# A change to a kernel

A Trainium2 kernel in raw Bass. Each change is traced through the code before it is run; then its result is given, and at the end why.

## The inputs

From the reference program:

~~~python
kernel_name = 'mk_seq_preln_d1_jaxref_r8_23dd58'
~~~

The reference program's inputs, by name, type and shape:

~~~text
L0_attn_hidden: float32 [8, 512, 128]
L0_attn_w_norm_in: float32 [128]
L0_attn_w_in_proj: float32 [128, 1544]
L0_attn_conv_w: float32 [256, 1, 4]
L0_attn_conv_b: float32 [256]
L0_attn_w_dt: float32 [8, 256]
L0_attn_b_dt: float32 [256]
L0_attn_A_log: float32 [8]
L0_attn_D: float32 [8]
L0_attn_w_norm_out: float32 [256]
L0_attn_w_out_proj: float32 [256, 128]
L0_ffn_gate_w: float32 [128, 4]
L0_ffn_gate_b: float32 [4]
L0_ffn_sw1: float32 [2, 128, 512]
L0_ffn_sb1: float32 [2, 512]
L0_ffn_sw2: float32 [2, 512, 128]
L0_ffn_sb2: float32 [2, 128]
L0_ffn_rw1: float32 [4, 128, 512]
L0_ffn_rb1: float32 [4, 512]
L0_ffn_rw2: float32 [4, 512, 128]
L0_ffn_rb2: float32 [4, 128]
~~~

## The kernel

This version passes the check below. Parts that the changes do not touch are left out, as marked.

~~~python
from contextlib import ExitStack
import numpy as np
import concourse.bass as bass
from concourse import mybir
ALU = mybir.AluOpType
ACT = mybir.ActivationFunctionType
AX_X = mybir.AxisListType.X
F32 = mybir.dt.float32
F32R = mybir.dt.float32r
BF16 = mybir.dt.bfloat16
P = 128
NCH = 4
SEQ = NCH * P
DI = 256
NB = DI // P
NH = 8
NP = NH // 2
HD = DI // NH
NS = 64
NG = 6
NE = 4
NF = 4
NBLK = NG * NF
TAPS = 4
RING = 3
LAG = 2
CHUNKS_FROM = 12
LATE = 4
LN_EPS = 1e-5
RMS_EPS = float(np.finfo(np.float32).eps)
CLAMP = 30.0
MASKED = -1e30
Z0, DT0, X0, B0, C0, WCOLS = 0, 256, 512, 768, 1280, 1792
def nth(s, per, k):
    if isinstance(s, int) and s * per + k <= 0:
        return None
    return s * per + k
def is_seq(s, n):
    return isinstance(s, int) and s == n
def build(nc, a, out):
# ... lines 41 to 43 left out
    with ExitStack() as ctx:
        def sb(name, shape, dt=F32):
            return ctx.enter_context(nc.sbuf_tensor(name, shape, dt))
        def sem(name):
            return ctx.enter_context(nc.semaphore(name))
        bank = [ctx.enter_context(nc.psum_tensor(f"bank{i}", [P, 512], F32)) for i in range(8)]
        HID = bank[0:2]
        FOUT = bank[2]
        TR = bank[3]
        MAIN = bank[4:8]
        TR_BF = TR[:, 0:256].bitcast(BF16)
# ... lines 55 to 66 left out
        BT = sb("BT", [P, NP, SEQ])
        CT = sb("CT", [P, NP, SEQ])
# ... lines 69 to 75 left out
        b2r = cols[:, 26:30]
        conv_b = cols[:, 30:32]
        wn_in = cols[:, 32:33]
        wn_out = cols[:, 33:35]
        b2sh = sb("b2sh", [P, 1])
        b2sum = sb("b2sum", [P, 1])
        conv_w = sb("conv_w", [P, NB, TAPS])
        w_dt = sb("w_dt", [NH, DI])
        wdtT = sb("wdtT", [NH, P])
# ... lines 85 to 98 left out
        def late_part(n):
            used[0] += n
            return late[:, used[0] - n:used[0]]
        w1h = sb("w1h", [P, NG, 512], F32R)
        w1l = sb("w1l", [P, NG, 512], F32R)
        w2h = sb("w2h", [P, NG, NF, P], F32R)
        w2l = sb("w2l", [P, NG, NF, P], F32R)
        x_in = sb("x_in", [P, NCH, P])
        st1 = sb("st1", [P, NCH, 6])
        mv1 = sb("mv1", [P, NCH, 2])
        v1 = sb("v1", [P, 2, NCH])
        rs1 = sb("rs1", [P, 2, NCH])
        one_rs = sb("one_rs", [P, NCH])
        mean_rs = sb("mean_rs", [P, NCH])
        hn = sb("hn", [P, NCH, P])
        xr = sb("xr", [P, NCH, P])
        hTh = sb("hTh", [P, SEQ], F32R)
        hTl = sb("hTl", [P, SEQ], F32R)
        xpad = sb("xpad", [P, NB, TAPS - 1 + SEQ])
        cv = sb("cv", [P, NB, SEQ])
        xs = sb("xs", [P, NCH, DI])
        sz = sb("sz", [P, NCH, DI])
        dtv = sb("dtv", [P, NCH, DI])
        sp = sb("sp", [P, NCH, DI])
        dsum = sb("dsum", [P, NCH * NH])
        dta = sb("dta", [P, NCH * NH])
        ecs = sb("ecs", [P, NCH, NH])
        tdx = sb("tdx", [P, NCH, NP])
        rem1 = sb("rem1", [P, NCH, NH])
        rem2 = sb("rem2", [P, NCH, NH])
        lparts = sb("lparts", [P, NCH, 3, NH], BF16)
        lT = sb("lT", [3 * NH, SEQ], BF16)
        btok = sb("btok", [P, NP * P])
        decay = sb("decay", [P, 2, NP, P])
        mg = sb("mg", [P, 2, NP, P])
        xw = sb("xw", [P, NP, 2, HD])
        xd = sb("xd", [P, DI])
        state = sb("state", [P, NP, 2 * HD])
        state_m = sb("state_m", [P, NP, 2 * HD])
        yt = sb("yt", [P, DI])
        yz = sb("yz", [P, DI])
# ... lines 140 to 142 left out
        rstd = sb("rstd", [P, NCH])
        yT = sb("yT", [P, NB, SEQ])
        x1 = late_part(NCH * P).rearrange("p (c d) -> p c d", c=NCH)
        st2 = sb("st2", [P, NCH, 6])
# ... lines 147 to 150 left out
        fn = late_part(NCH * P).rearrange("p (c d) -> p c d", c=NCH)
        fTh = sb("fTh", [P, SEQ], F32R)
        fTl = sb("fTl", [P, SEQ], F32R)
        lg = sb("lg", [P, NCH, NE])
        gmax = sb("gmax", [P, NCH])
# ... lines 156 to 164 left out
        gparts = sb("gparts", [P, NCH, 3, NE], BF16)
        gT = sb("gT", [3 * NE, SEQ], BF16)
        wbc = late_part(NE * SEQ).rearrange("p (e t) -> p e t", e=NE)
        act_f = late_part(RING * SEQ).rearrange("p (r t) -> p r t", r=RING)
        act_h = sb("act_h", [P, RING, SEQ], F32R)
        act_l = sb("act_l", [P, RING, SEQ], F32R)
        acc = late_part(SEQ)
        term = late_part(SEQ)
        out_t = late_part(NCH * P).rearrange("p (c d) -> p c d", c=NCH)
        def f(ap):
            return ap.bitcast(F32)
# ... lines 176 to 179 left out
        fh_set, fl_set = sem("fh_set"), sem("fl_set")
        x_loaded = sem("x_loaded")
        ln1_stats = sem("ln1_stats")
        ln1_mv = sem("ln1_mv")
        ln1_v = sem("ln1_v")
        ln1_rs = sem("ln1_rs")
        hn_ready = sem("hn_ready")
        hnT_psum = sem("hnT_psum")
        hTh_ready = sem("hTh_ready")
        hTl_ready = sem("hTl_ready")
        xr_scales = sem("xr_scales")
        xr_ready = sem("xr_ready")
        proj_psum = sem("proj_psum")
        xpad_ready = sem("xpad_ready")
        sz_ready = sem("sz_ready")
        dtv_ready = sem("dtv_ready")
        b_ready = sem("b_ready")
        c_ready = sem("c_ready")
        c2_ready = sem("c2_ready")
        conv_step = sem("conv_step")
        xtok_psum = sem("xtok_psum")
        xs_ready = sem("xs_ready")
        dt_clamped = sem("dt_clamped")
        dt_exp = sem("dt_exp")
        dt_log = sem("dt_log")
        dt_steps = sem("dt_steps")
        lcs_psum = sem("lcs_psum")
        ecs_ready = sem("ecs_ready")
        lpart_steps = sem("lpart_steps")
        lT_psum = sem("lT_psum")
        lT_ready = sem("lT_ready")
        seg_psum = sem("seg_psum")
        decay_ready = sem("decay_ready")
        btok_psum = sem("btok_psum")
        btok_ready = sem("btok_ready")
        g_psum = sem("g_psum")
        mg_ready = sem("mg_ready")
        xw_ready = sem("xw_ready")
        xd_ready = sem("xd_ready")
        y_psum = sem("y_psum")
        s_psum = sem("s_psum")
# ... lines 221 to 260 left out
        def bodies(eng, body):
            body(0, None, None)
            body(1, 0, None)
            body(2, 1, 0)
            with eng.Fori(3, n_seq - 1) as s:
                body(s, s - 1, s - 2)
            body(n_seq - 1, n_seq - 2, n_seq - 3)
            body(None, n_seq - 1, n_seq - 2)
            body(None, None, n_seq - 1)
        def block_at(i, prev, older):
            q, b = (older, NBLK - LATE + i) if i < LATE else (prev, i - LATE)
            return None if q is None or i < 0 else (q, b)
        def at(k):
            return slice(k * P, (k + 1) * P)
        @block.sync
        def _(sp_eng):
            src = [a["sb1"].rearrange("n (b p) -> (n b) p", p=P), a["rb1"].rearrange("n (b p) -> (n b) p", p=P),
                   a["sb2"], a["rb2"], a["conv_b"].rearrange("(b p) -> b p", p=P),
                   a["w_norm_in"].rearrange("(b p) -> b p", p=P), a["w_norm_out"].rearrange("(b p) -> b p", p=P)]
            sp_eng.dma_start(x_in[:], x_dram[0]).then_inc(x_loaded, 16)
# ... lines 281 to 290 left out
            sp_eng.dma_start(gw[:], a["gate_w"]).then_inc(small_in, 16)
            sp_eng.dma_start(conv_w[:], a["conv_w"].rearrange("(b p) one k -> p b (one k)", p=P)).then_inc(small_in, 16)
            sp_eng.dma_start(w_out_raw[:], a["w_out_proj"].rearrange("(b p) o -> p b o", p=P)).then_inc(small_in, 16)
            sp_eng.dma_start(wf_raw[:, 0, 0:2, :], a["sw1"].rearrange("n d f -> d n f")).then_inc(wf_in, 16)
# ... lines 295 to 299 left out
            def body(s, prev, older):
                if s is not None and not is_seq(s, n_seq - 1):
                    sp_eng.wait_ge(xr_ready, nth(s, 4, 4))
                    sp_eng.dma_start(x_in[:], x_dram[s + 1]).then_inc(x_loaded, 16)
                if older is not None:
                    sp_eng.wait_ge(out_ready, nth(older, 1, 1))
                    sp_eng.dma_start(out_dram[older], out_t).then_inc(out_stored, 16)
# ... lines 307 to 309 left out
        def _(pe):
            mm = nc.tensor.matmul
            def split(dst, stat_h, stat_l, mov_h, mov_l):
                mm(dst, stat_h, mov_l, start=True, stop=False)
                mm(dst, stat_l, mov_h, start=False, stop=False)
                return mm(dst, stat_h, mov_h, start=False, stop=True)
# ... lines 316 to 322 left out
            def proj(s, j):
                dst = MAIN[j % 4]
                pe.wait_ge(hTl_ready, nth(s, 1, 1))
                if is_seq(s, 0) and j in (0, 2):
                    pe.wait_ge(weights_set, 1 + j // 2)
                if j == 0 and (v := nth(s, 4, 0)) is not None:
                    pe.wait_ge(yz_ready, v)
                if j == 1 and (v := nth(s, 8, 0)) is not None:
                    pe.wait_ge(decay_ready, v)
                if j == 2 and (v := nth(s, 4, 0)) is not None:
                    pe.wait_ge(x1_ready, v)
                if j in (4, 5):
                    pe.wait_ge(xpad_ready, nth(s, 2, j - 3))
                if j in (6, 7, 8, 9):
                    pe.wait_ge(dtv_ready, nth(s, 4, j - 5))
                if j >= 10:
                    dst = MAIN[j - 10]
                    last, k = ((b_ready, 3), (b_ready, 4), (xs_ready, 1), (xs_ready, 2))[j - 10]
                    pe.wait_ge(last, nth(s, 2 if last is xs_ready else 4, k))
                if j < 2:
                    ins = split(dst[:], wh[:, X0 + j * P:X0 + (j + 1) * P], wl[:, X0 + j * P:X0 + (j + 1) * P], hTh[:], hTl[:])
                elif j < 6:
                    c = j - 2
                    ins = split(dst[:], hTh[:, at(c)], hTl[:, at(c)], wh[:, 0:512], wl[:, 0:512])
                else:
                    k = B0 + (j - 6) * P
                    ins = split(dst[:], wh[:, k:k + P], wl[:, k:k + P], hTh[:], hTl[:])
                ins.then_inc(proj_psum, 1)
            def x_tokens(s, i):
                pe.wait_ge(b_ready, nth(s, 4, i + 1))
                if i == 0:
                    pe.wait_ge(conv_step, nth(s, 8, 8))
                for j in range(2):
                    for b in range(NB):
                        ins = nc.tensor.transpose(MAIN[2 + i][:, at(2 * j + b)], cv[:, b, at(2 * i + j)], ident[:])
                ins.then_inc(xtok_psum, 1)
            def lcs(s, prev, older):
                if older is not None:
                    pe.wait_ge(out_ready, nth(older, 1, 1))
                elif prev is not None:
                    pe.wait_ge(gate_logits, nth(prev, 3, 1))
                if is_seq(s, 0):
                    pe.wait_ge(tables_set, 14)
                pe.wait_ge(dt_steps, nth(s, 3, 3))
                mm(TR[:, 0:32], upto[:], dta[:], start=True, stop=True)
                mm(TR[:, 32:64], ones[:], dta[:], start=True, stop=True).then_inc(lcs_psum, 1)
            def l_transposes(s):
                pe.wait_ge(ecs_ready, nth(s, 3, 3))
                pe.wait_ge(lpart_steps, nth(s, 5, 5))
                for c in range(NCH):
                    ins = nc.tensor.transpose(TR_BF[0:3 * NH, at(c)], lparts[:, c, :, :].rearrange("p a h -> p (a h)"), ident_bf[:])
                ins.then_inc(lT_psum, 1)
# ... lines 375 to 442 left out
            def out_projection(s):
# ... lines 444 to 448 left out
                ins.then_inc(o_psum, 1)
            def f_transposes(s, prev):
                pe.wait_ge(yT_ready, nth(prev, 4, 4))
                for c in range(NCH):
                    pe.wait_ge(fn_ready, nth(prev, 4, c + 1))
                    ins = nc.tensor.transpose(TR[:, at(c)], fn[:, c, :], ident[:])
                ins.then_inc(fT_psum, 1)
            def gate(prev):
                pe.wait_ge(fTl_ready, nth(prev, 1, 1))
                for c in range(NCH):
                    ins = split(TR[:, c * NE:(c + 1) * NE], fTh[:, at(c)], fTl[:, at(c)], gwh[:], gwl[:])
                ins.then_inc(gate_psum, 1)
# ... lines 461 to 475 left out
            def first(prev, b):
                if is_seq(prev, 0) and b == 0:
                    pe.wait_ge(fl_set, 2)
                g, k = divmod(b, NF)
                if (v := nth(prev, NBLK, b - 1)) is not None:
                    pe.wait_ge(act_ready, v)
                if b == 0:
                    pe.wait_ge(fTl_ready, nth(prev, 1, 1))
                split(HID[b % 2][:], w1h[:, g, at(k)], w1l[:, g, at(k)], fTh[:], fTl[:]).then_inc(hid_psum, 1)
            def second(prev, b):
                g, k = divmod(b, NF)
                begins = b in (0, 8, 12, 16, 20)
                ends = b in (7, 11, 15, 19, 23)
                if b == 0:
                    if (v := nth(prev, 4, 0)) is not None:
                        pe.wait_ge(term_ready, v)
                if b == 8:
                    pe.wait_ge(shared_ready, nth(prev, 1, 1))
                if b in (12, 16, 20):
                    pe.wait_ge(term_ready, nth(prev, 4, b // 4 - 2))
                r = b % RING
                pe.wait_ge(act_l_ready, nth(prev, NBLK, b + 1))
                mm(FOUT[:], w2h[:, g, k, :], act_l[:, r, :], start=begins, stop=False)
                mm(FOUT[:], w2l[:, g, k, :], act_h[:, r, :], start=False, stop=False)
                mm(FOUT[:], w2h[:, g, k, :], act_h[:, r, :], start=False, stop=ends).then_inc(second_done, 1)
            def out_transposes(prev, older):
                if prev is not None:
                    pe.wait_ge(gate_logits, nth(prev, 3, 1))
                else:
                    pe.wait_ge(fTl_ready, nth(older, 1, 1))
                pe.wait_ge(acc_ready, nth(older, 4, 4))
                for c in range(NCH):
                    ins = nc.tensor.transpose(TR[:, at(c)], acc[:, at(c)], ident[:])
                ins.then_inc(outT_psum, 1)
            def scan_part(s, prev, older, i):
                if i == 0:
                    proj(s, 0)
                    proj(s, 1)
                if i == 2:
                    proj(s, 2)
                    proj(s, 3)
                if i == 3:
                    proj(s, 4)
                if i == 4:
                    proj(s, 5)
                    proj(s, 6)
                    proj(s, 7)
                if i in (5, 6):
                    proj(s, i + 3)
                    x_tokens(s, i - 5)
                if i == 7:
                    proj(s, 10)
                    proj(s, 11)
                if i in (8, 9):
                    proj(s, i + 4)
                if i == 9:
                    lcs(s, prev, older)
                if i == 10:
                    l_transposes(s)
                if i >= CHUNKS_FROM:
                    c, step = divmod(i - CHUNKS_FROM, 3)
                    if step == 0:
                        segments(s, c)
                        if c < NCH - 1:
                            b_tokens(s, c)
                    if step == 1:
                        if c > 0:
                            y_transposes(s, c - 1)
                        gram(s, c, prev)
                    if step == 2:
                        if c == NCH - 1 and not is_seq(s, n_seq - 1):
                            hn_transposes(s + 1)
                        y_product(s, c)
            def body(s, prev, older):
                for i in range(NBLK):
                    if prev is not None:
                        if i == 4:
                            f_transposes(s, prev)
                        if i == 5:
                            gate(prev)
                    if s is not None and i != CHUNKS_FROM:
                        scan_part(s, prev, older, i)
                    if prev is not None:
                        if i == 10:
                            g_transposes(s, prev)
                        if i in (11, 12):
                            weight_rows(s, prev, 2 * i - 22)
                            weight_rows(s, prev, 2 * i - 21)
                    if s is not None and i == CHUNKS_FROM:
                        scan_part(s, prev, older, i)
                    if older is not None and i == 7:
                        out_transposes(prev, older)
                    if new := block_at(i, prev, older):
                        first(*new)
                    if old := block_at(i - LAG, prev, older):
                        second(*old)
                if prev is not None:
                    second(prev, NBLK - LATE - 2)
                if s is not None:
                    y_transposes(s, NCH - 1)
                if prev is not None:
                    second(prev, NBLK - LATE - 1)
                if s is not None:
                    out_projection(s)
            pe.wait_ge(tables_set, 1)
            pe.wait_ge(rows_in, 7 * 16)
            nc.tensor.transpose(MAIN[0][:, 0:35], rows[:], ident[0:35, 0:35]).then_inc(cols_psum, 1)
            hn_transposes(0)
            pe.wait_ge(w_scaled, 1)
            nc.tensor.transpose(MAIN[1][0:NH, 0:P], w_raw[:, 1536:1544], ident[:]).then_inc(wdtT_psum, 1)
            pe.wait_ge(wdtT_set, 1)
            pe.wait_ge(wdt_in, 16)
            mm(MAIN[2][:, 0:DI], wdtT[:], w_dt[:], start=True, stop=True).then_inc(wdt_psum, 1)
            bodies(pe, body)
        @block.scalar
        def _(act):
            nc.scalar.preload_act_table_set("natural_log_exp_and_others")
            def ffn_high(k):
                if k == 0:
                    act.wait_ge(wf_in, 4 * 16)
                    nc.scalar.copy(w1h[:], wf_raw[:, 0]).then_inc(fh_set, 1)
                else:
                    nc.scalar.copy(w2h[:].rearrange("p n b o -> p (n b o)"), wf_raw[:, 1].rearrange("p n f -> p (n f)"))\
                        .then_inc(fh_set, 1)
            def hT(s):
                act.wait_ge(hnT_psum, nth(s, 1, 1))
                nc.scalar.copy(hTh[:], TR[:]).then_inc(hTh_ready, 1)
            def x_copy(s, b):
                act.wait_ge(proj_psum, nth(s, 14, b + 1))
                nc.scalar.copy(xpad[:, b, TAPS - 1:], MAIN[b][:]).then_inc(xpad_ready, 1)
            def fT(prev):
                act.wait_ge(fT_psum, nth(prev, 1, 1))
                nc.scalar.copy(fTh[:], TR[:]).then_inc(fTh_ready, 1)
            def silu_z(s, c):
                act.wait_ge(proj_psum, nth(s, 14, c + 3))
                nc.scalar.activation(sz[:, c, :], MAIN[(c + 2) % 4][:, 0:DI], ACT.Silu).then_inc(sz_ready, 1)
            def b_copy(s, b):
                act.wait_ge(proj_psum, nth(s, 14, b + 7))
                nc.scalar.copy(BT[:, b, :], MAIN[(b + 2) % 4][:]).then_inc(b_ready, 1)
            def c_copy(s, b):
                act.wait_ge(proj_psum, nth(s, 14, b + 11))
                nc.scalar.copy(CT[:, b, :], MAIN[b][:]).then_inc(c2_ready, 1)
            def silu_x(s, i):
                act.wait_ge(xtok_psum, nth(s, 2, i + 1))
                nc.scalar.activation(xs[:, 2 * i:2 * i + 2, :].rearrange("p c d -> p (c d)"), MAIN[2 + i][:], ACT.Silu)\
                    .then_inc(xs_ready, 1)
            def softplus(s):
                act.wait_ge(dt_clamped, nth(s, 1, 1))
                nc.scalar.activation(sp[:], sp[:], ACT.Exp).then_inc(dt_exp, 1)
                act.wait_ge(dt_exp, nth(s, 1, 1))
                nc.scalar.activation(sp[:], sp[:], ACT.Ln, bias=1.0).then_inc(dt_log, 1)
            def gate_exps(prev):
                act.wait_ge(gate_logits, nth(prev, 3, 3))
                nc.scalar.activation(gexp[:], lg[:], ACT.Exp).then_inc(gate_exp, 1)
            def chunk_decays(s):
                act.wait_ge(lcs_psum, nth(s, 1, 1))
                nc.scalar.activation(ecs[:].rearrange("p c h -> p (c h)"), TR[:, 0:32], ACT.Exp).then_inc(ecs_ready, 1)
                tot = TR[:, 32:64].rearrange("p (c n t) -> p c n t", n=NP, t=2)
                for t in range(2):
                    q = slice(64 * t, 64 * t + 64)
                    nc.scalar.activation(tdx[q, :, :], tot[q, :, :, t], ACT.Exp).then_inc(ecs_ready, 1)
            def weight_copy(prev, e):
                act.wait_ge(wbc_psum, nth(prev, 4, e + 1))
                nc.scalar.copy(wbc[:, e, :], MAIN[3 - e % 2][:]).then_inc(wbc_ready, 1)
# ... lines 640 to 647 left out
            def keep_x1(prev, older):
                if older is not None:
                    act.wait_ge(out_ready, nth(older, 1, 1))
                act.wait_ge(x1_ready, nth(prev, 4, 4))
                nc.scalar.copy(x1_kept[:], x1).then_inc(x1_kept_ready, 1)
# ... lines 653 to 672 left out
                act.wait_ge(yT_psum, nth(s, 4, c + 1))
                nc.scalar.copy(yT[:, :, at(c)], TR[:, 0:DI].rearrange("p (b t) -> p b t", t=P)).then_inc(yT_ready, 1)
            def scan_part(s, i):
                if i == 0:
                    x_copy(s, 0)
                    x_copy(s, 1)
                if i == 2:
                    nc.scalar.preload_act_table_set("silu_and_others")
                    silu_z(s, 0)
                    silu_z(s, 1)
                if i in (3, 4):
                    silu_z(s, i - 1)
                if i == 4:
                    b_copy(s, 0)
                    b_copy(s, 1)
                if i in (5, 6):
                    b_copy(s, i - 3)
                    silu_x(s, i - 5)
                if i in (8, 9):
                    c_copy(s, i - 6)
                if i == 9:
                    if is_seq(s, 0):
                        ffn_high(0)
                    chunk_decays(s)
                if i >= CHUNKS_FROM:
                    c, step = divmod(i - CHUNKS_FROM, 3)
                    if step == 0:
                        decays(s, c)
                    if step == 1 and c > 0:
                        y_out(s, c - 1)
                    if step == 2 and c == NCH - 1 and not is_seq(s, n_seq - 1):
                        hT(s + 1)
            def body(s, prev, older):
                for i in range(NBLK):
                    if prev is not None and i == 4:
                        fT(prev)
                    if prev is not None and i in (11, 12):
                        weight_copy(prev, 2 * i - 22)
                        weight_copy(prev, 2 * i - 21)
                    if s is not None:
                        scan_part(s, i)
                    if is_seq(s, 0) and i == 14:
                        ffn_high(1)
                    if prev is not None and i == 9:
                        keep_x1(prev, older)
                    if new := block_at(i, prev, older):
                        relu(*new)
                    if s is not None and i == 6:
                        nc.scalar.preload_act_table_set("natural_log_exp_and_others")
                    if prev is not None and i == 6:
                        gate_exps(prev)
                    if s is not None and i == 6:
                        softplus(s)
                    if prev is not None and i == 7 + LATE + LAG:
                        shared_out(prev)
                if s is not None:
                    y_out(s, NCH - 1)
# ... lines 730 to 743 left out
        def _(dve):
            v_ = nc.vector
            def split_small():
                dve.wait_ge(a_set, 1)
                v_.tensor_scalar(a_neg[:], a_exp[:], -1.0 / HD, None, ALU.mult).then_inc(a_set, 1)
                v_.tensor_copy(gwh[:], gw[:]).then_inc(a_set, 1)
                dve.wait_ge(a_set, 3)
                v_.tensor_tensor(gwl[:], gw[:], f(gwh[:]), ALU.subtract).then_inc(a_set, 1)
                for b in range(NB):
                    v_.tensor_scalar(w_out[:, b, :], w_out_raw[:, b, :], wn_out[:, b:b + 1], None, ALU.mult).then_inc(a_set, 1)
                dve.wait_ge(a_set, 6)
            def norm1(s):
# ... lines 756 to 762 left out
                dve.wait_ge(ln1_mv, nth(s, 4, 4))
                v_.tensor_scalar(v1[:, 0, :], mv1[:, :, 1], LN_EPS, None, ALU.add).then_inc(ln1_v, 1)
                v_.tensor_scalar(v1[:, 1, :], mv1[:, :, 1], 1.0 + RMS_EPS, LN_EPS * RMS_EPS, ALU.mult, ALU.add).then_inc(ln1_v, 1)
            def norm1_apply(s):
                dve.wait_ge(ln1_rs, nth(s, 1, 1))
                if (v := nth(s, 1, 0)) is not None:
                    dve.wait_ge(hnT_psum, v)
                for c in range(NCH):
                    v_.tensor_scalar(hn[:, c, :], x_in[:, c, :], mv1[:, c, 0:1], rs1[:, 1, c:c + 1], ALU.subtract, ALU.mult)\
                        .then_inc(hn_ready, 1)
            def residual(s):
                v_.tensor_scalar(one_rs[:], rs1[:, 0, :], 1.0, None, ALU.add).then_inc(xr_scales, 1)
                v_.tensor_tensor(mean_rs[:], mv1[:, :, 0], rs1[:, 0, :], ALU.mult).then_inc(xr_scales, 1)
                dve.wait_ge(xr_scales, nth(s, 2, 2))
                for c in range(NCH):
                    v_.tensor_scalar(xr[:, c, :], x_in[:, c, :], one_rs[:, c:c + 1], mean_rs[:, c:c + 1], ALU.mult, ALU.subtract)\
                        .then_inc(xr_ready, 1)
            def hT_low(s):
                dve.wait_ge(hTh_ready, nth(s, 1, 1))
                v_.tensor_tensor(hTl[:], TR[:], f(hTh[:]), ALU.subtract).then_inc(hTl_ready, 1)
            def conv(s, b):
                dve.wait_ge(xpad_ready, nth(s, 2, b + 1))
                v_.tensor_scalar(cv[:, b, :], xpad[:, b, 0:SEQ], conv_w[:, b, 0:1], conv_b[:, b:b + 1], ALU.mult, ALU.add)\
                    .then_inc(conv_step, 1)
                for k in range(1, TAPS):
                    dve.wait_ge(conv_step, nth(s, 8, 4 * b + k))
                    v_.scalar_tensor_tensor(cv[:, b, :], xpad[:, b, k:k + SEQ], conv_w[:, b, k:k + 1], cv[:, b, :],
                                            ALU.mult, ALU.add).then_inc(conv_step, 1)
            def dt_add(s, c):
                dve.wait_ge(sz_ready, nth(s, 4, c + 1))
                v_.tensor_tensor(dtv[:, c, :], MAIN[(c + 2) % 4][:, DI:2 * DI], b_dt[:], ALU.add).then_inc(dtv_ready, 1)
            def dt_clamp(s):
                dve.wait_ge(dtv_ready, nth(s, 4, 4))
                v_.tensor_scalar(sp[:], dtv[:], CLAMP, None, ALU.min).then_inc(dt_clamped, 1)
            def dt_decay(s):
                dve.wait_ge(dt_log, nth(s, 1, 1))
                v_.tensor_tensor(dtv[:], dtv[:], sp[:], ALU.max).then_inc(dt_steps, 1)
                dve.wait_ge(dt_steps, nth(s, 3, 1))
                v_.tensor_reduce(dsum[:], dtv[:].rearrange("p c (h d) -> p (c h) d", d=HD), AX_X, ALU.add).then_inc(dt_steps, 1)
                dve.wait_ge(dt_steps, nth(s, 3, 2))
                v_.tensor_tensor(dta[:].rearrange("p (c h) -> p c h", h=NH), dsum[:].rearrange("p (c h) -> p c h", h=NH),
                                 a_neg[:].unsqueeze(1).to_broadcast([P, NCH, NH]), ALU.mult).then_inc(dt_steps, 1)
            def three_parts(src, parts, r1, r2, steps, s, per, first):
                v_.tensor_copy(parts[:, :, 0, :], src).then_inc(steps, 1)
                dve.wait_ge(steps, nth(s, per, first + 1))
                v_.tensor_tensor(r1[:], src, parts[:, :, 0, :], ALU.subtract).then_inc(steps, 1)
                dve.wait_ge(steps, nth(s, per, first + 2))
# ... lines 810 to 814 left out
            def l_parts(s):
                dve.wait_ge(ecs_ready, nth(s, 3, 3))
                three_parts(TR[:, 0:32].rearrange("p (c h) -> p c h", h=NH), lparts, rem1, rem2, lpart_steps, s, 5, 0)
            def lT_copy(s):
                dve.wait_ge(lT_psum, nth(s, 1, 1))
                v_.tensor_copy(lT[:], TR_BF[0:3 * NH, :]).then_inc(lT_ready, 1)
            def c_copy(s, b):
                dve.wait_ge(proj_psum, nth(s, 14, b + 11))
                v_.tensor_copy(CT[:, b, :], MAIN[b][:]).then_inc(c_ready, 1)
            def attend(s, c, step):
                if step == 1:
                    for hf in range(2):
                        dve.wait_ge(g_psum, nth(s, 8, 2 * c + hf + 1))
                        dve.wait_ge(decay_ready, nth(s, 8, 2 * c + hf + 1))
                        if hf == 0 and (v := nth(s, 4, c)) is not None:
                            dve.wait_ge(y_psum, v)
                        v_.tensor_tensor(mg[:, hf, :, :].rearrange("p n l -> p (n l)"), MAIN[2 + hf][:],
                                         decay[:, hf, :, :].rearrange("p n l -> p (n l)"), ALU.mult).then_inc(mg_ready, 1)
                if step == 2:
                    dve.wait_ge(y_psum, nth(s, 4, c + 1))
                    dve.wait_ge(xd_ready, nth(s, 4, c + 1))
                    if c == 0:
                        v_.tensor_tensor(yt[:], MAIN[0][:, 0:DI], xd[:], ALU.add).then_inc(y_steps, 1)
                        dve.wait_ge(y_steps, nth(s, 10, 1))
                    else:
                        first = 3 * c - 2
                        v_.tensor_tensor(yt[:].rearrange("p (h d) -> p h d", h=NH),
                                         MAIN[0][:, DI:2 * DI].rearrange("p (h d) -> p h d", h=NH),
                                         ecs[:, c, :].unsqueeze(2).to_broadcast([P, NH, HD]), ALU.mult).then_inc(y_steps, 1)
                        dve.wait_ge(y_steps, nth(s, 10, first + 1))
                        v_.tensor_tensor(yt[:], MAIN[0][:, 0:DI], yt[:], ALU.add).then_inc(y_steps, 1)
                        dve.wait_ge(y_steps, nth(s, 10, first + 2))
                        v_.tensor_tensor(yt[:], yt[:], xd[:], ALU.add).then_inc(y_steps, 1)
                        dve.wait_ge(y_steps, nth(s, 10, first + 3))
                    if (v := nth(s, 4, c)) is not None:
                        dve.wait_ge(ssq_ready, v)
                        dve.wait_ge(yT_psum, v)
                    v_.tensor_tensor(yz[:], yt[:], sz[:, c, :], ALU.mult).then_inc(yz_ready, 1)
                    if c < NCH - 1:
                        first = (0, 2, 5)[c]
                        if c > 0:
                            v_.tensor_tensor(state_m[:], state[:], tdx[:, c, :].unsqueeze(2).to_broadcast([P, NP, 2 * HD]),
                                             ALU.mult).then_inc(state_step, 1)
                            dve.wait_ge(state_step, nth(s, 8, first + 1))
                            first += 1
                        dve.wait_ge(s_psum, nth(s, 3, c + 1))
                        if (v := nth(s, 4, c + 1 if c > 0 else 0)) is not None:
                            dve.wait_ge(y_psum, v)
                        own = MAIN[1][:, 0:256].rearrange("p (n d) -> p n d", n=NP)
                        for t in range(2):
                            q, d = slice(64 * t, 64 * t + 64), slice(HD * t, HD * t + HD)
                            if c == 0:
                                v_.tensor_copy(state[q, :, d], own[q, :, d]).then_inc(state_step, 1)
                            else:
                                v_.tensor_tensor(state[q, :, d], own[q, :, d], state_m[q, :, d], ALU.add).then_inc(state_step, 1)
                        dve.wait_ge(state_step, nth(s, 8, first + 2))
            def mean_square(s):
                dve.wait_ge(ssq_ready, nth(s, 4, 4))
                v_.tensor_scalar(msq[:], ssq[:], 1.0 / DI, RMS_EPS, ALU.mult, ALU.add).then_inc(msq_ready, 1)
            def add_residual(prev):
                if is_seq(prev, 0):
# ... lines 876 to 880 left out
                for c in range(NCH):
                    v_.scalar_tensor_tensor(x1[:, c, :], MAIN[2][:, at(c)], rstd[:, c:c + 1], xr[:, c, :], ALU.mult, ALU.add)\
                        .then_inc(x1_ready, 1)
            def norm2(prev):
# ... lines 885 to 891 left out
                dve.wait_ge(ln2_mv, nth(prev, 4, 4))
                v_.tensor_scalar(v2[:], mv2[:, :, 1], LN_EPS, None, ALU.add).then_inc(ln2_v, 1)
            def norm2_apply(prev):
                dve.wait_ge(ln2_rs, nth(prev, 1, 1))
                for c in range(NCH):
                    v_.tensor_scalar(fn[:, c, :], x1[:, c, :], mv2[:, c, 0:1], rs2[:, c:c + 1], ALU.subtract, ALU.mult)\
                        .then_inc(fn_ready, 1)
            def fT_low(prev):
                dve.wait_ge(fTh_ready, nth(prev, 1, 1))
                v_.tensor_tensor(fTl[:], TR[:], f(fTh[:]), ALU.subtract).then_inc(fTl_ready, 1)
            def logits(prev):
                dve.wait_ge(gate_psum, nth(prev, 1, 1))
                v_.tensor_tensor(lg[:], TR[:, 0:NCH * NE].rearrange("p (c e) -> p c e", e=NE),
                                 gb[:].unsqueeze(1).to_broadcast([P, NCH, NE]), ALU.add).then_inc(gate_logits, 1)
                dve.wait_ge(gate_logits, nth(prev, 3, 1))
                v_.tensor_reduce(gmax[:], lg[:], AX_X, ALU.max).then_inc(gate_logits, 1)
                dve.wait_ge(gate_logits, nth(prev, 3, 2))
                v_.tensor_tensor(lg[:], lg[:], gmax[:].unsqueeze(2).to_broadcast([P, NCH, NE]), ALU.subtract).then_inc(gate_logits, 1)
            def top_two(prev):
                def step(k):
                    dve.wait_ge(gate_steps, nth(prev, 13, k))
                dve.wait_ge(gate_exp, nth(prev, 1, 1))
                v_.tensor_reduce(gsum[:], gexp[:], AX_X, ALU.add).then_inc(gate_steps, 1)
                step(1)
                v_.reciprocal(gsum[:], gsum[:]).then_inc(gate_steps, 1)
                step(2)
                v_.tensor_tensor(gw_n[:], gexp[:], gsum[:].unsqueeze(2).to_broadcast([P, NCH, NE]), ALU.mult).then_inc(gate_steps, 1)
                step(3)
                mine = gw_n[:].unsqueeze(3).to_broadcast([P, NCH, NE, NE])
                other = gw_n[:].unsqueeze(2).to_broadcast([P, NCH, NE, NE])
                v_.tensor_tensor(above[:], mine, other, ALU.is_lt).then_inc(gate_steps, 1)
                v_.tensor_tensor(level[:], mine, other, ALU.is_le).then_inc(gate_steps, 1)
                step(5)
                v_.tensor_tensor(level[:].rearrange("p c e j -> p c (e j)"), level[:].rearrange("p c e j -> p c (e j)"),
                                 lower[:].rearrange("p e j -> p (e j)").unsqueeze(1).to_broadcast([P, NCH, NE * NE]),
                                 ALU.mult).then_inc(gate_steps, 1)
                step(6)
                v_.tensor_tensor(above[:], above[:], level[:], ALU.max).then_inc(gate_steps, 1)
                step(7)
                v_.tensor_reduce(rank[:], above[:].rearrange("p c e j -> p (c e) j"), AX_X, ALU.add).then_inc(gate_steps, 1)
                step(8)
                v_.scalar_tensor_tensor(kept[:].rearrange("p c e -> p (c e)"), rank[:], 1.5, gw_n[:].rearrange("p c e -> p (c e)"),
                                        ALU.is_lt, ALU.mult).then_inc(gate_kept, 1)
                dve.wait_ge(gate_kept, nth(prev, 1, 1))
                three_parts(kept[:], gparts, grem1, grem2, gate_steps, prev, 13, 8)
            def gT_copy(prev):
                dve.wait_ge(gT_psum, nth(prev, 1, 1))
                v_.tensor_copy(gT[:], B2_BF[0:3 * NE, :]).then_inc(gT_ready, 1)
            def act_low(prev, b):
                r = b % RING
                dve.wait_ge(act_ready, nth(prev, NBLK, b + 1))
                v_.tensor_tensor(act_l[:, r, :], act_f[:, r, :], f(act_h[:, r, :]), ALU.subtract).then_inc(act_l_ready, 1)
            def routed_out(prev, e):
                dve.wait_ge(second_done, nth(prev, NBLK, 12 + 4 * e))
                dve.wait_ge(wbc_ready, nth(prev, 4, 4))
                if (v := nth(prev, 4, e)) is not None:
                    dve.wait_ge(acc_ready, v)
                v_.scalar_tensor_tensor(term, FOUT[:], b2r[:, e:e + 1], wbc[:, e, :], ALU.add, ALU.mult).then_inc(term_ready, 1)
            def store(prev):
                dve.wait_ge(x1_kept_ready, nth(prev, 1, 1))
                dve.wait_ge(outT_psum, nth(prev, 1, 1))
                if (v := nth(prev, 16, 0)) is not None:
                    dve.wait_ge(out_stored, v)
                v_.tensor_tensor(out_t.rearrange("p c d -> p (c d)"), TR[:], x1_kept[:].rearrange("p c d -> p (c d)"), ALU.add)\
                    .then_inc(out_ready, 1)
            def scan_part(s, i):
                last = is_seq(s, n_seq - 1)
                if i == 1:
                    conv(s, 0)
                if i == 2:
                    dt_add(s, 0)
                    dt_add(s, 1)
                if i == 3:
                    dt_add(s, 2)
                if i == 4:
                    dt_add(s, 3)
                    dt_clamp(s)
                if i == 7:
                    c_copy(s, 0)
                    c_copy(s, 1)
                if i == 8:
                    dt_decay(s)
                if i == 9:
                    l_parts(s)
                if i == 10:
                    lT_copy(s)
                    residual(s)
                if i >= CHUNKS_FROM:
                    attend(s, *divmod(i - CHUNKS_FROM, 3))
                if i == 15 and not last:
                    norm1(s + 1)
                if i == 18 and not last:
                    norm1_apply(s + 1)
            def body(s, prev, older):
                for i in range(NBLK):
                    if prev is not None:
                        if i == 1:
                            norm2_apply(prev)
                        if i == 4:
                            fT_low(prev)
                    if s is not None:
                        scan_part(s, i)
                    if prev is not None:
                        if i == 0:
                            add_residual(prev)
                            norm2(prev)
                        if i == 5:
                            logits(prev)
                        if i == 7:
                            top_two(prev)
                        if i == 10:
                            gT_copy(prev)
                    if is_seq(s, 0) and i == 3:
                        split_small()
                    if older is not None and i == 7:
                        store(older)
                    if new := block_at(i, prev, older):
                        act_low(*new)
                    if s is not None:
                        if i == 2:
                            conv(s, 1)
                        if i == NBLK - 1 and not is_seq(s, n_seq - 1):
                            hT_low(s + 1)
                    if older is not None and i == 3 + LAG:
                        routed_out(older, 3)
                    if prev is not None and i in (15 + LAG, 19 + LAG):
                        routed_out(prev, (i - 15 - LAG) // 4)
                if s is not None:
                    mean_square(s)
                if prev is not None:
                    routed_out(prev, 2)
            norm1(0)
            dve.wait_ge(cols_set, 1)
            dve.wait_ge(win_in, 16)
            v_.tensor_scalar(w_raw, w_raw, wn_in, None, ALU.mult).then_inc(w_scaled, 1)
            norm1_apply(0)
            dve.wait_ge(w_scaled, 1)
            v_.tensor_copy(wh[:, X0:], w_raw[:, 256:1536]).then_inc(wh_set, 1)
            dve.wait_ge(wh_set, 1)
            v_.tensor_tensor(wl[:, X0:], w_raw[:, 256:1536], f(wh[:, X0:]), ALU.subtract).then_inc(weights_set, 1)
            hT_low(0)
# ... lines 1033 to 1041 left out
        def _(pool):
            g = nc.gpsimd
            def ffn_low(k):
                pool.wait_ge(fh_set, k + 1)
                if k == 0:
                    g.tensor_tensor(w1l[:], wf_raw[:, 0], f(w1h[:]), ALU.subtract).then_inc(fl_set, 1)
# ... lines 1048 to 1050 left out
            def rsqrt1(s):
                pool.wait_ge(ln1_v, nth(s, 2, 2))
                g.tensor_tensor(rs1[:].rearrange("p a c -> p (a c)"), v1[:].rearrange("p a c -> p (a c)"), half[:], ALU.pow)\
                    .then_inc(ln1_rs, 1)
            for t, v in ((ident, 0.0), (half, -0.5), (state, 0.0)):
                g.memset(t[:], v).then_inc(zeros_set, 1)
            g.memset(xpad[:, :, 0:TAPS - 1], 0.0).then_inc(zeros_set, 1)
            pool.wait_ge(zeros_set, 4)
            g.affine_select(out=ident[:], in_=ident[:], pattern=[[-1, P]], compare_op=ALU.not_equal, fill=1.0, base=0,
                            channel_multiplier=1).then_inc(tables_set, 1)
            rsqrt1(0)
            for t, v in ((ident_bf, 0.0), (ones, 1.0), (upto, 1.0), (mask, 0.0), (pick_head, 0.0),
                         (minus_head, 0.0), (pick_expert, 0.0), (lower, 1.0)):
                g.memset(t[:], v).then_inc(zeros_set, 1)
            pool.wait_ge(zeros_set, 12)
            g.affine_select(out=ident_bf[:], in_=ident_bf[:], pattern=[[-1, P]], compare_op=ALU.not_equal, fill=1.0, base=0,
                            channel_multiplier=1).then_inc(tables_set, 1)
            g.affine_select(out=upto[:], in_=upto[:], pattern=[[1, P]], compare_op=ALU.is_ge, fill=0.0, base=0,
                            channel_multiplier=-1).then_inc(tables_set, 1)
            g.affine_select(out=mask[:], in_=mask[:], pattern=[[0, NP], [1, P]], compare_op=ALU.is_ge, fill=MASKED, base=0,
                            channel_multiplier=-1).then_inc(tables_set, 1)
            g.affine_select(out=lower[:], in_=lower[:], pattern=[[1, NE], [-1, NE]], compare_op=ALU.is_gt, fill=0.0, base=0,
                            channel_multiplier=0).then_inc(tables_set, 1)
            k = 5
            for t, n, v in ((pick_head, NH, 1.0), (minus_head, NH, -1.0), (pick_expert, NE, 1.0)):
                for part in range(3):
                    g.affine_select(out=t[:], in_=t[:], pattern=[[-1, n], [0, P]], compare_op=ALU.not_equal, fill=v,
                                    base=-part * n, channel_multiplier=1).then_inc(tables_set, 1)
                    k += 1
                    pool.wait_ge(tables_set, k)
            def rsqrt2(prev):
                pool.wait_ge(ln2_v, nth(prev, 1, 1))
                g.tensor_tensor(rs2[:], v2[:], half[:, 0:NCH], ALU.pow).then_inc(ln2_rs, 1)
            def rsqrt_y(s):
                pool.wait_ge(msq_ready, nth(s, 1, 1))
                g.tensor_tensor(rstd[:], msq[:], half[:, 0:NCH], ALU.pow).then_inc(rstd_ready, 1)
            def skip(s, c):
                if c == 0:
                    pool.wait_ge(xs_ready, nth(s, 2, 2))
                if (v := nth(s, 4, c)) is not None:
                    pool.wait_ge(yz_ready, v)
                g.tensor_tensor(xd[:].rearrange("p (h d) -> p h d", h=NH), xs[:, c, :].rearrange("p (h d) -> p h d", h=NH),
                                d_bc[:].unsqueeze(2).to_broadcast([P, NH, HD]), ALU.mult).then_inc(xd_ready, 1)
            def weigh(s, c):
                for hf in range(2):
                    pool.wait_ge(decay_ready, nth(s, 8, 2 * c + hf + 1))
                    if hf == 0 and (v := nth(s, 3, c)) is not None:
                        pool.wait_ge(s_psum, v)
                    g.tensor_tensor(xw[:, :, hf, :], xs[:, c, :].rearrange("p (n t d) -> p n t d", n=NP, t=2)[:, :, hf, :],
                                    decay[:, hf, :, P - 1:P].to_broadcast([P, NP, HD]), ALU.mult).then_inc(xw_ready, 1)
            def add_term(prev, e):
                pool.wait_ge(term_ready, nth(prev, 4, e + 1))
                if e == 0:
                    pool.wait_ge(shared_ready, nth(prev, 1, 1))
                else:
                    pool.wait_ge(acc_ready, nth(prev, 4, e))
                g.tensor_tensor(acc, acc, term, ALU.add).then_inc(acc_ready, 1)
            def body(s, prev, older):
                last = is_seq(s, n_seq - 1)
                if prev is not None:
                    rsqrt2(prev)
                if older is not None:
                    add_term(older, 3)
                if is_seq(s, 0):
                    ffn_low(0)
                for i in range(CHUNKS_FROM, NBLK):
                    c, step = divmod(i - CHUNKS_FROM, 3)
                    if is_seq(s, 0) and i == CHUNKS_FROM + 4:
                        ffn_low(1)
                    if s is not None and step == 0:
                        skip(s, c)
                        if c < NCH - 1:
                            weigh(s, c)
                    if s is not None and i == 16 and not last:
                        rsqrt1(s + 1)
                    if prev is not None and i in (15 + LAG, 19 + LAG):
                        add_term(prev, (i - 15 - LAG) // 4)
                if prev is not None:
                    add_term(prev, 2)
                if s is not None:
                    rsqrt_y(s)
            bodies(pool, body)
_INS = ["hidden", "w_norm_in", "w_in_proj", "conv_w", "conv_b", "w_dt", "b_dt", "A_log", "D", "w_norm_out", "w_out_proj"]
_FFN = ["gate_w", "gate_b", "sw1", "sb1", "sw2", "sb2", "rw1", "rb1", "rw2", "rb2"]
def kernel(**inputs):
# ... lines 1136 to 1140 left out
    for name in ["L0_attn_" + n for n in _INS] + ["L0_ffn_" + n for n in _FFN]:
        v = np.ascontiguousarray(inputs[name])
        arrays[name + "_dram"] = v
        args[name.split("_", 2)[2]] = nc.dram_tensor(name + "_dram", v.shape, _mybir.dt.from_np(v.dtype), kind="ExternalInput").ap()
    out = nc.dram_tensor("out_dram", inputs["L0_attn_hidden"].shape, _mybir.dt.float32, kind="ExternalOutput").ap()
# ... lines 1146 to 1149 left out
~~~

## The check

Each version is built for the chip and then run in the instruction-level simulator with its race detector on. The run must end, and the outputs must be finite and agree with the reference within bounds. A version can fail by a data race, a semaphore race, a deadlock, NaN or inf, wrong values, a read of memory that it has not written, or a refusal by the build. The simulator fills memory that was never written with NaN and refuses most reads of bytes that still belong to an earlier tile.

## Change 1, to the kernel above

~~~diff
--- before.py
+++ after.py
@@ -197,6 +197,7 @@
         c_ready = sem("c_ready")
         c2_ready = sem("c2_ready")
         conv_step = sem("conv_step")
+        conv1_step = sem("conv1_step")
         xtok_psum = sem("xtok_psum")
         xs_ready = sem("xs_ready")
         dt_clamped = sem("dt_clamped")
@@ -351,7 +352,8 @@
             def x_tokens(s, i):
                 pe.wait_ge(b_ready, nth(s, 4, i + 1))
                 if i == 0:
-                    pe.wait_ge(conv_step, nth(s, 8, 8))
+                    pe.wait_ge(conv_step, nth(s, 4, 4))
+                    pe.wait_ge(conv1_step, nth(s, 4, 4))
                 for j in range(2):
                     for b in range(NB):
                         ins = nc.tensor.transpose(MAIN[2 + i][:, at(2 * j + b)], cv[:, b, at(2 * i + j)], ident[:])
@@ -528,9 +530,9 @@
                     proj(s, 11)
                 if i in (8, 9):
                     proj(s, i + 4)
-                if i == 9:
+                if i == 10:
                     lcs(s, prev, older)
-                if i == 10:
+                if i == 11:
                     l_transposes(s)
                 if i >= CHUNKS_FROM:
                     c, step = divmod(i - CHUNKS_FROM, 3)
@@ -549,8 +551,6 @@
             def body(s, prev, older):
                 for i in range(NBLK):
                     if prev is not None:
-                        if i == 4:
-                            f_transposes(s, prev)
                         if i == 5:
                             gate(prev)
                     if s is not None and i != CHUNKS_FROM:
@@ -567,6 +567,8 @@
                         out_transposes(prev, older)
                     if new := block_at(i, prev, older):
                         first(*new)
+                    if prev is not None and i == LATE - 1:
+                        f_transposes(s, prev)
                     if old := block_at(i - LAG, prev, older):
                         second(*old)
                 if prev is not None:
@@ -690,7 +692,7 @@
                     silu_x(s, i - 5)
                 if i in (8, 9):
                     c_copy(s, i - 6)
-                if i == 9:
+                if i == 10:
                     if is_seq(s, 0):
                         ffn_high(0)
                     chunk_decays(s)
@@ -704,7 +706,7 @@
                         hT(s + 1)
             def body(s, prev, older):
                 for i in range(NBLK):
-                    if prev is not None and i == 4:
+                    if prev is not None and i == LATE - 1:
                         fT(prev)
                     if prev is not None and i in (11, 12):
                         weight_copy(prev, 2 * i - 22)
@@ -780,13 +782,13 @@
             def hT_low(s):
                 dve.wait_ge(hTh_ready, nth(s, 1, 1))
                 v_.tensor_tensor(hTl[:], TR[:], f(hTh[:]), ALU.subtract).then_inc(hTl_ready, 1)
-            def conv(s, b):
-                dve.wait_ge(xpad_ready, nth(s, 2, b + 1))
-                v_.tensor_scalar(cv[:, b, :], xpad[:, b, 0:SEQ], conv_w[:, b, 0:1], conv_b[:, b:b + 1], ALU.mult, ALU.add)\
+            def conv(s):
+                dve.wait_ge(xpad_ready, nth(s, 2, 1))
+                v_.tensor_scalar(cv[:, 0, :], xpad[:, 0, 0:SEQ], conv_w[:, 0, 0:1], conv_b[:, 0:1], ALU.mult, ALU.add)\
                     .then_inc(conv_step, 1)
                 for k in range(1, TAPS):
-                    dve.wait_ge(conv_step, nth(s, 8, 4 * b + k))
-                    v_.scalar_tensor_tensor(cv[:, b, :], xpad[:, b, k:k + SEQ], conv_w[:, b, k:k + 1], cv[:, b, :],
+                    dve.wait_ge(conv_step, nth(s, 4, k))
+                    v_.scalar_tensor_tensor(cv[:, 0, :], xpad[:, 0, k:k + SEQ], conv_w[:, 0, k:k + 1], cv[:, 0, :],
                                             ALU.mult, ALU.add).then_inc(conv_step, 1)
             def dt_add(s, c):
                 dve.wait_ge(sz_ready, nth(s, 4, c + 1))
@@ -956,8 +958,6 @@
                     .then_inc(out_ready, 1)
             def scan_part(s, i):
                 last = is_seq(s, n_seq - 1)
-                if i == 1:
-                    conv(s, 0)
                 if i == 2:
                     dt_add(s, 0)
                     dt_add(s, 1)
@@ -971,11 +971,11 @@
                     c_copy(s, 1)
                 if i == 8:
                     dt_decay(s)
-                if i == 9:
+                if i == 10:
                     l_parts(s)
-                if i == 10:
+                    residual(s)
+                if i == 11:
                     lT_copy(s)
-                    residual(s)
                 if i >= CHUNKS_FROM:
                     attend(s, *divmod(i - CHUNKS_FROM, 3))
                 if i == 15 and not last:
@@ -1008,8 +1008,8 @@
                     if new := block_at(i, prev, older):
                         act_low(*new)
                     if s is not None:
-                        if i == 2:
-                            conv(s, 1)
+                        if i == 1:
+                            conv(s)
                         if i == NBLK - 1 and not is_seq(s, n_seq - 1):
                             hT_low(s + 1)
                     if older is not None and i == 3 + LAG:
@@ -1078,6 +1078,14 @@
                                     base=-part * n, channel_multiplier=1).then_inc(tables_set, 1)
                     k += 1
                     pool.wait_ge(tables_set, k)
+            def conv(s):
+                pool.wait_ge(xpad_ready, nth(s, 2, 2))
+                g.tensor_scalar(cv[:, 1, :], xpad[:, 1, 0:SEQ], conv_w[:, 1, 0:1], conv_b[:, 1:2], ALU.mult, ALU.add)\
+                    .then_inc(conv1_step, 1)
+                for k in range(1, TAPS):
+                    pool.wait_ge(conv1_step, nth(s, 4, k))
+                    g.scalar_tensor_tensor(cv[:, 1, :], xpad[:, 1, k:k + SEQ], conv_w[:, 1, k:k + 1], cv[:, 1, :],
+                                            ALU.mult, ALU.add).then_inc(conv1_step, 1)
             def rsqrt2(prev):
                 pool.wait_ge(ln2_v, nth(prev, 1, 1))
                 g.tensor_tensor(rs2[:], v2[:], half[:, 0:NCH], ALU.pow).then_inc(ln2_rs, 1)
@@ -1109,6 +1117,8 @@
                 last = is_seq(s, n_seq - 1)
                 if prev is not None:
                     rsqrt2(prev)
+                if s is not None:
+                    conv(s)
                 if older is not None:
                     add_term(older, 3)
                 if is_seq(s, 0):
~~~

### Trace

1. The diff, hunk by hunk.
- New semaphore `conv1_step`.
- `x_tokens` waits `conv_step` 4 and `conv1_step` 4 per sequence, in place of `conv_step` 8.
- PE `lcs` moves from i=9 to 10 and `l_transposes` from 10 to 11 (bank TR).
- `f_transposes` moves from the start of i=4 to i=3, between `first` and `second`.
- ACT: `chunk_decays` and `ffn_high(0)` move to i=10, and `fT` to i=3.
- DVE: `conv` handles only block 0, at i=1 after `act_low`. `l_parts` moves to 10 and `lT_copy` to 11; `residual` stays at 10, after `l_parts`.
- Pool: a new `conv` computes `cv[:, 1, :]` from `xpad[:, 1]`, `conv_w[:, 1]` and `conv_b[:, 1:2]`, placed after `rsqrt2` and before `add_term(older, 3)`.

2. Counts. DVE increments `conv_step` once in the first operation and once for each of k=1..3, so 4 per sequence. At s=0 the inner waits are 1, 2, 3 and PE waits 4. At s=1 the inner waits are 5, 6, 7 and PE waits 8. At s=n-1 PE waits 4n. Pool does the same on `conv1_step`. Each semaphore has one incrementing engine, and each increment is waited for before that engine's next one inside the chain, so no count can be met by another increment.

3. Is the Pool operand set legal? All of it is SBUF: `xpad`, `cv`, and two [P, 1] scalars, and no PSUM tensor is touched. Slices are `xpad[:, 1, k:k + SEQ]`, 512 wide, with k at most 3, which fits TAPS-1+SEQ = 515. `conv_b[:, 1:2]` is the second of the two columns 30:32. The Trainium skill places elementwise work on GPSIMD as slower, not forbidden. It does not say whether `scalar_tensor_tensor` is accepted there, so a small build risk stays open.

4. Does Pool read its own stale bytes? Each tap reads `cv[:, 1, :]` written by the tap before, after `pool.wait_ge(conv1_step, nth(s, 4, k))`. The GPSIMD page of the Trainium skill says consecutive Pool instructions are no barrier between cores; here the completion wait stands between them, and partitions match.

5. Who fills the inputs? `xpad[:, 1, 3:]` is written by `x_copy(s, 1)`, whose increment brings `xpad_ready` to 2 at s=0, the value Pool waits for. The left pad is Pool's own memset, closed by `zeros_set` 4. `conv_b` lies in `cols`. DVE waits `cols_set` before scaling `w_raw`, then reaches `weights_set`; `proj(0, 0)` waits `weights_set` 1, and `xpad_ready` follows `proj_psum`. That chain orders `cols` before Pool.

6. `conv_w` arrives by DMA on `small_in`, and no printed Pool line waits for `small_in`. The order must therefore come through `xpad_ready`, that is through ACT's prelude or DVE before `hT_low(0)`. The ACT prelude (730 to 743) is left out, as are DVE lines 1033 to 1041. `split_small` reads `gw`, another `small_in` load, after `a_set` 1 with no `small_in` wait of its own; that fits an ACT wait before the bodies but also a DVE one in the omitted prelude. If only DVE waits, after `hT_low(0)`, Pool would race the DMA. The printed lines do not decide it. This remains a possible data race.

7. May Pool's accesses be overtaken at the next sequence? `x_copy(s+1, 1)` rewrites `xpad[:, 1]` after `proj_psum` of s+1. PE issued those projections after `x_tokens(s, 0)`, which waited for all four `conv1_step` increments. Pool's next `cv` write waits for `xpad_ready` of s+1, which follows projections behind the `cv` transposes. The tensor page says matmuls complete in program order, so both reuses close.

8. Does moving `f_transposes` to i=3 let `fT` overwrite `fTh` too early? Blocks 20 to 23 of older run at i=0..3 and read `fTh`/`fTl`. At i=3 `first(older, 23)` precedes `f_transposes`, so `fT_psum` fires after that last read. ACT then writes `fTh`, and DVE writes `fTl` after `fTh_ready`. `second(older, 21)` behind it does not use `fTh`. This closes.

9. Can i=3 deadlock? ACT's `fT` sits before `silu_z(s, 2)` and `relu(older, 23)`. PE ahead of `f_transposes` needs `xpad_ready` (ACT i=0) and `act_ready` for block 22 (ACT i=2). `fn_ready` comes from DVE i=1, whose `ln2_rs` comes from Pool's `rsqrt2`, which stands before Pool's `conv`. Nothing needed lies behind ACT's wait. In `body(1, 0, None)`, `block_at(3)` gives None and `f_transposes` still runs, since it is guarded by `prev` alone.

10. Is TR free at i=3? `f_transposes` waits for `yT_ready` 4 of prev, after ACT's last copy from TR. The lines of `y_transposes` that order it after `hT_low(s)` are left out, but that pair's relative place is untouched. `gate` at i=5 waits `fTl_ready`, so TR has been read by then.

11. The shifted TR chain. `out_transposes` at i=7 is consumed by `store`; `lcs` waits `out_ready` when older exists, else `gate_logits`. ACT reads TR at 10, then DVE's `l_parts` waits `ecs_ready` 3, so no two engines share the bank. `l_transposes` at 11 waits `ecs_ready` 3 and `lpart_steps` 5. DVE copies at 11 after `lT_psum`. Next TR users in the scan are `b_tokens` from i=12 and `y_transposes` from i=16; `segments` at 12 consumes `lT`, with its waits left out.

12. Deadlock at i=10 and 11? PE `lcs` needs DVE i=8. DVE's `l_parts` needs ACT i=10, which needs `lcs_psum` and, at s=0, the `wf_in` loads. `gT_copy` follows on DVE and needs PE's `g_transposes` at 10, behind `lcs` only. PE's `l_transposes` at 11 needs DVE i=10, and DVE's `lT_copy` at 11 needs PE 11. ACT's `weight_copy` at 11 needs `weight_rows` after `l_transposes`. `keep_x1` at i=9 now precedes `chunk_decays`; its `out_ready` comes from DVE i=7. No cycle.

13. Pool order. `conv(s)` waits only for ACT i=0. `add_term(older, 3)` comes later, and `out_transposes` at i=7 waits for it, with no path back into `conv`. At s=0 `ffn_low(0)` waits for `fh_set` 1 from ACT i=10, after `conv(0)` has released `x_tokens`. This closes.

14. Weighing. All printed chains hold. The riskiest new access is Pool's read and write of `cv[:, 1, :]`, closed by the `conv1_step` waits. Open risks are the unseen `small_in` ordering for `conv_w`, first in time, and the build's acceptance of the Pool operation. Neither is shown to fail, so a pass is forecast.

Verdict before the run: it passes the check (chance of passing: 62 in 100).

### Result

The version was refused by the build.

~~~text
ValueError: I-5919: Engine Pool is invalid for TensorScalarPtr instruction. Must be DVE. A scalar_tensor_tensor runs only on the Vector engine (DVE), and the compiler refuses the program. Use nc.vector.scalar_tensor_tensor
  line 1142, in _: bodies(pool, body)
  line 263, in bodies: body(0, None, None)
  line 1121, in body: conv(s)
  line 1087, in conv: g.scalar_tensor_tensor(cv[:, 1, :], xpad[:, 1, k:k + SEQ], conv_w[:, 1, k:k + 1], cv[:, 1, :],
~~~

## Trying a fix

The build stops at line 1087, the `g.scalar_tensor_tensor` in the new Pool `conv`: this operation runs only on DVE. Step 3 left that acceptance open. The `g.tensor_scalar` before it was issued without a refusal, and no other printed Pool line uses the refused form. Each tap needs a multiply and an add, so a 512-wide scratch. `mg[:, 0]` is idle then: `proj(s, 0)` waits `yz_ready`, which DVE gives after `y_psum` for the last chunk; DVE rewrites `mg` only after `g_psum`, behind `x_tokens`. Counts become 1 + 3 * 2 = 7. Step 6's open order of `conv_w` can be closed too: DVE's first `conv_step` increment follows its own read of `conv_w` and `conv_b`.

~~~diff
--- before.py
+++ after.py
@@ -354,5 +354,5 @@
                 if i == 0:
                     pe.wait_ge(conv_step, nth(s, 4, 4))
-                    pe.wait_ge(conv1_step, nth(s, 4, 4))
+                    pe.wait_ge(conv1_step, nth(s, 7, 7))
                 for j in range(2):
                     for b in range(NB):
@@ -1080,11 +1080,14 @@
                     pool.wait_ge(tables_set, k)
             def conv(s):
+                tap = mg[:, 0, :, :].rearrange("p n l -> p (n l)")
                 pool.wait_ge(xpad_ready, nth(s, 2, 2))
+                pool.wait_ge(conv_step, nth(s, 4, 1))
                 g.tensor_scalar(cv[:, 1, :], xpad[:, 1, 0:SEQ], conv_w[:, 1, 0:1], conv_b[:, 1:2], ALU.mult, ALU.add)\
                     .then_inc(conv1_step, 1)
                 for k in range(1, TAPS):
-                    pool.wait_ge(conv1_step, nth(s, 4, k))
-                    g.scalar_tensor_tensor(cv[:, 1, :], xpad[:, 1, k:k + SEQ], conv_w[:, 1, k:k + 1], cv[:, 1, :],
-                                            ALU.mult, ALU.add).then_inc(conv1_step, 1)
+                    pool.wait_ge(conv1_step, nth(s, 7, 2 * k - 1))
+                    g.tensor_scalar(tap, xpad[:, 1, k:k + SEQ], conv_w[:, 1, k:k + 1], None, ALU.mult).then_inc(conv1_step, 1)
+                    pool.wait_ge(conv1_step, nth(s, 7, 2 * k))
+                    g.tensor_tensor(cv[:, 1, :], cv[:, 1, :], tap, ALU.add).then_inc(conv1_step, 1)
             def rsqrt2(prev):
                 pool.wait_ge(ln2_v, nth(prev, 1, 1))
~~~

Pool keeps block 1 and uses only forms it already issues. Waits 1 to 6 order every tap, and PE waits 7 per sequence. The scratch adds no space. The new `conv_step` wait needs DVE's i=1, whose only fresh need from Pool is `rsqrt2`, issued earlier, so no cycle shows. Remaining risks are a use of `mg` in left-out lines, and a second fault in the moved TR users that the build refusal hid. Chance of passing: 80 in 100.

The patched version passed the check.

The build now accepts the kernel and the check passes (the patched version was not run on a chip). This cures the fault: Pool keeps block 1. The `conv_step` wait is extra order, and its need is not proven. It gives up Pool's freedom to start before DVE's first block-0 step. That `mg` is idle rests partly on the left-out `y_product`; the race detector reported nothing.

## Why change 1 failed

The message gives the rule: this operation has one legal engine, the Vector engine. Before the change both blocks' taps were issued through `v_` in the DVE `conv(s, b)`, so they met it. Splitting a tap into a `tensor_scalar` multiply and a `tensor_tensor` add removes the restricted operation from Pool and leaves two that the build accepts there.

On a chip. The build refuses this version, so no program exists and nothing reaches a chip.

The trace in hindsight. Step 3 went wrong. It confirmed SBUF placement and slice widths, then left the acceptance of `scalar_tensor_tensor` on Pool as "a small build risk". The pairing of operation and engine was named but weighed lightly, and step 14 forecast a pass over it. Step 14 also called the `small_in` order the risk that is first in time, although a refusal by the build comes before any run. The printed code offered a hint, not a proof: every printed `scalar_tensor_tensor` in the original kernel is issued through `v_`, while Pool's printed operations there are `g.tensor_tensor`, `g.memset` and `g.affine_select`.

Step 6 raised a missing order between the `small_in` load of `conv_w` and Pool's read. The refused version never ran, and the patched version adds a `conv_step` wait that puts Pool's read behind DVE's own read of `conv_w`, so neither result shows whether the race was real. The wait that orders DVE's read after the load is in left-out lines.

The count of 4 per sequence in step 2 was right for the refused version.

Step 9 has a slip that does not change its conclusion. `first(older, 23)` waits for `act_ready` to count 22 blocks, so the last block it needs is block 21, from ACT i=1, and not block 22 from ACT i=2.

To carry over. When a change moves an instruction to another engine, check that the operation itself exists on that engine, as well as its operands' memory and shapes. In this case `scalar_tensor_tensor` is refused on Pool, while the multiply as `tensor_scalar` and the add as `tensor_tensor` are accepted.
